# A change to a kernel

A Trainium2 kernel in raw Bass. Each change is traced through the code before it is run; then its result is given, and at the end why.

## The inputs

From the reference program:

~~~python
kernel_name = 'mk_seq_preln_d1_jaxref_r4_45c061'
~~~

The reference program's inputs, by name, type and shape:

~~~text
L0_attn_x: float32 [4, 512, 512]
L0_attn_Wq: float32 [512, 512]
L0_attn_Wk: float32 [512, 512]
L0_attn_Wv: float32 [512, 512]
L0_attn_Wo: float32 [512, 512]
L0_attn_Wg1: float32 [512, 32]
L0_attn_Wg2: float32 [32, 512]
L0_attn_norm_weight: float32 [512]
L0_ffn_gate_W_packed: int32 [4096, 256]
L0_ffn_gate_scales: float32 [4096, 16]
L0_ffn_up_W_packed: int32 [4096, 256]
L0_ffn_up_scales: float32 [4096, 16]
L0_ffn_down_W_packed: int32 [512, 2048]
L0_ffn_down_scales: float32 [512, 128]
~~~

## The kernel

This version passes the check below. Parts that the changes do not touch are left out, as marked.

~~~python
from contextlib import ExitStack
import numpy as np
import concourse.bass as bass
from concourse import mybir
from concourse.alu_op_type import AluOpType as ALU
ACT = mybir.ActivationFunctionType
F32 = mybir.dt.float32
F32R = mybir.dt.float32r
F16 = mybir.dt.float16
I32 = mybir.dt.int32
P = 128
BATCH, SEQ, EMBED = 4, 512, 512
HEADS, HD = 16, 32
MLP = 4096
KT = EMBED // P
CHUNKS = SEQ // P
TILES = BATCH * CHUNKS
QB = 4
BLK = 256
BLOCKS = MLP // BLK
UNITS = 3
PAIRS = 2 * BLOCKS
ROWS = TILES // 2
OPS = 7
A11, S1, A12, A22, S3, S2, S4 = range(OPS)
B11, B21, B22, T1, T2, T3, T4 = range(OPS)
C11, C22, C21, C12 = range(4)
LN_EPS, RMS_EPS = 1e-5, 1e-6
RSQRT_SEED = 1597463007.0
GATE, UP, DOWN = range(UNITS)
# ... lines 31 to 37 stand in the diff
    theta = np.power(f(10000.0), f(-2.0) * np.arange(half, dtype=f) / f(HD)).astype(f)
    ang = np.arange(SEQ, dtype=f)[:, None] * theta[None, :]
    cos, sin = np.cos(ang.astype(np.float64)), np.sin(ang.astype(np.float64))
    rot = np.stack([np.concatenate([cos, cos], 1), np.concatenate([-sin, sin], 1)], 0)
    rot = rot.reshape(2, CHUNKS, P, HD).transpose(2, 0, 1, 3).astype(f)
    lam = -(2.0 ** (-8.0 * (np.arange(HEADS) + 1.0) / HEADS)).astype(f).astype(np.float64)
    i = np.arange(P)
    diff = (i[None, :] - i[:, None]).astype(np.float64)
    mask = np.where(diff[None] >= 0, np.exp(lam[:, None, None] * np.maximum(diff[None], 0)), 0.0)
    mask = mask.reshape(KT, QB, P, P).transpose(2, 1, 0, 3).astype(f)
    decay_q = np.exp(lam[:, None] * (i[None, :] + 1.0)).reshape(KT, QB, P)
    decay_q = np.repeat(decay_q.transpose(1, 0, 2), HD, axis=0).astype(f)
    decay_k = np.exp(lam[None, :] * (P - 1.0 - i[:, None])).astype(f)
    lam_c = np.repeat(np.exp(lam * P).reshape(KT, QB).T, HD, axis=0).astype(f)
# ... lines 52 to 54 left out
def build(nc, x, wq, wk, wv, wo, wg1, wg2, norm_w, packed, scales,
          rot, mask, decay_q, decay_k, lam_c, ident, out):
    ctx = ExitStack()
    with ctx:
# ... lines 59 to 62 left out
        acc = sb("acc", [P, TILES, EMBED])
# ... lines 64 to 70 left out
        ln2 = sb("ln2", [P, TILES, 2])
        r1 = sb("r1", [P, TILES])
        nm1 = sb("nm1", [P, TILES])
        r2 = sb("r2", [P, TILES])
# ... lines 75 to 86 left out
        with ExitStack() as att:
            xn = sb("xn", [P, 512], F32, att)
            xth = sb("xth", [P, KT, P], F32R, att)
# ... lines 90 to 95 left out
            rb = sb("rb", [P, 2, 512], F32, att)
            qa = sb("qa", [P, 2, 512], F32, att)
            xtl = sb("xtl", [P, KT, P], F32R, att)
            kd = sb("kd", [P, 512], F32, att)
            g1s = sb("g1s", [P, KT, 4, HD], F32R, att)
            g2s = sb("g2s", [P, 512], F32R, att)
            g4 = sb("g4", [P, P], F32R, att)
            g4h = sb("g4h", [P, P], F32R, att)
            rotT = sb("rotT", [P, 2, CHUNKS, HD], F32, att)
            qr = sb("qr", [P, 2, 512], F32, att)
            dqT = sb("dqT", [P, KT, P], F32, att)
            qT = sb("qT", [P, KT, P], F32, att)
            kT = sb("kT", [P, KT, P], F32, att)
            maskT = sb("maskT", [P, QB, 512], F32, att)
            vs = sb("vs", [P, 2, 512], F32, att)
            qdT = sb("qdT", [P, KT, P], F32, att)
            st = sb("st", [P, KT, P], F32, att)
            pr = sb("pr", [P, QB, 512], F32, att)
            otl = sb("otl", [P, KT, P], F32R, att)
            nw = sb("nw", [P, KT], F32, att)
            dkT = sb("dkT", [P, HEADS], F32, att)
# ... lines 117 to 124 stand in the diff
        cxa = sb("cxa", [P, 512])
        cxb = sb("cxb", [P, 512])
        xoh1 = sb("xoh1", [P, OPS, 2, 512], F32R)
        xol1 = sb("xol1", [P, OPS, 2, 512], F32R)
        with ExitStack() as att_w:
            w_hi = [sb(f"w_hi{n}", [P, KT, 512], F32R, att_w) for n in range(3)]
            w_lo = [sb(f"w_lo{n}", [P, KT, 512], F32R, att_w) for n in range(3)]
            xst = sb("xst", [P, 2 * OPS * P], F32, att_w)
        xoh0 = sb("xoh0", [P, OPS, 2, 512], F32R)
        xol0 = sb("xol0", [P, OPS, 2, 512], F32R)
        xoh, xol = [xoh0, xoh1], [xol0, xol1]
        w_hi.append(wo_h)
        w_lo.append(wo_l)
        x_stage = [xst[:]] + 4 * [ws[:].rearrange("p a s m -> p (a s m)"), stg[:]]
        def x1_group(k):
            return X1_ORDER[k // 4], 2 * (k % 4), min(2, OPS - 2 * (k % 4)), x_stage[k // 4]
        bank = [ctx.enter_context(nc.psum_tensor(f"bank{n}", [P, 512], F32)) for n in range(8)]
        BQ, BK, BS, BV, BO = bank[0], bank[1], bank[2:6], bank[6], bank[7]
# ... lines 143 to 147 left out
        s_x = [sem(f"s_x{b}") for b in range(BATCH)]
# ... lines 149 to 153 left out
        s_g2 = sem("s_g2")
# ... lines 155 to 160 left out
        s_ghi = sem("s_ghi")
        s_glo = sem("s_glo")
# ... lines 163 to 165 left out
        s_ntl = sem("s_ntl")
# ... lines 167 to 170 left out
        xt_ps, xt_hi, xt_lo = sem("xt_ps"), sem("xt_hi"), sem("xt_lo")
        qk_ps, g1_ps, v_ps, gate_ps = sem("qk_ps"), sem("g1_ps"), sem("v_ps"), sem("gate_ps")
        g_hi, g_lo = sem("g_hi"), sem("g_lo")
        qk_silu = sem("qk_silu")
        v_sb, gate_tanh = sem("v_sb"), sem("gate_tanh")
        rope_a, rope_b, rope_c = sem("rope_a"), sem("rope_b"), sem("rope_c")
        kd_done = sem("kd_done")
# ... lines 178 to 198 left out
        NT = 11
        def batches(eng, body, passage):
            for b in range(BATCH):
                for c in range(CHUNKS - 2 * (b == BATCH - 1)):
                    body(b, c)
            passage()
        def near_end(b, c, ahead):
            return isinstance(b, int) and b * CHUNKS + c + ahead >= TILES
        def at_start(b, c):
            return isinstance(b, int) and b == 0 and c == 0
        def wait(eng, signal, count):
            if not isinstance(count, int) or count > 0:
                eng.wait_ge(signal, count)
        def kvs(b, c):
            return b * (CHUNKS - 1) + c
        block = ctx.enter_context(nc.Block())
        @block.sync
        def _(sp):
            xv = x.rearrange("b (c p) d -> p (b c) d", p=P)
            w_view = [w.rearrange("(k p) n -> p k n", p=P) for w in (wq, wk, wv, wo)]
            def load_x(b):
                sp.dma_start(acc[:, 4 * b:4 * b + 4, :], xv[:, 4 * b:4 * b + 4, :]
                             ).then_inc(s_x[b], 16)
            def load_w(n, slot):
                for h in range(2):
                    sp.dma_start(w_in[:, slot, 1024 * h:1024 * h + 1024]
                                 .rearrange("p (k n) -> p k n", k=2),
                                 w_view[n][:, 2 * h:2 * h + 2, :]).then_inc(s_w[n][h], 16)
            for t in range(2):
# ... lines 228 to 237 stand in the diff
            sp.wait_ge(s_wlo, 2)
            load_w(3, 0)
            sp.dma_start(dqT[:], decay_q).then_inc(s_tab, 16)
            sp.dma_start(dkT[:], decay_k).then_inc(s_tab, 16)
            sp.dma_start(lamT[:], lam_c).then_inc(s_tab, 16)
            sp.dma_start(maskT[:], mask.rearrange("p r g t -> p r (g t)")).then_inc(s_tab, 16)
            for b in range(2, BATCH):
                load_x(b)
            def load_unit(q, u):
                k = q * UNITS + u
                wait(sp, dq_bits, 5 * k)
                sp.dma_start(pk, packed[bass.ds(k, 1), :, :].rearrange("a p w -> p (a w)")
                             ).then_inc(s_pk, 16)
                wait(sp, dq_f, k)
                src = scales[bass.ds(k, 1), :, :].rearrange("a r w -> (a r) w")
                sp.dma_start(sc, src.unsqueeze(1).broadcast_to([8, 16, 512])
# ... lines 254 to 256 left out
            sp.wait_ge(x1t_ps, 4 * ROWS)
            with sp.Fori(1, BLOCKS) as q:
# ... lines 259 to 261 left out
            for t in range(TILES):
                sp.wait_ge(y_add, ROWS * (PAIRS - 2) + t + 1)
                sp.dma_start(ov[:, t, :], acc[:, t, :]).then_inc(s_out, 16)
            sp.wait_ge(s_out, 16 * TILES)
        @block.scalar
        def _(act):
            A = nc.scalar.activation
            act.dma_start(idt[:], ident).then_inc(s_id, 16)
            act.dma_start(g1_in, wg1.rearrange("(k p) n -> p k n", p=P)).then_inc(s_g1, 16)
            def weight_hi(n, slot, h):
                act.wait_ge(s_w[n][h], 16)
                A(w_hi[n][:, 2 * h:2 * h + 2, :],
                  w_in[:, slot, 1024 * h:1024 * h + 1024].rearrange("p (k n) -> p k n", k=2),
                  ACT.Copy).then_inc(s_whi, 1)
            def wo_hi():
                act.wait_ge(s_nw, 16)
                for h in range(2):
                    act.wait_ge(s_w[3][h], 16)
                for k in range(KT):
                    A(w_hi[3][:, k, :], w_in[:, 0, 512 * k:512 * k + 512], ACT.Copy,
                      scale=nw[:, k:k + 1]).then_inc(s_whi, 1)
            def norm1(t, ln):
                act.wait_ge(s_r1, ln)
                act.wait_ge(xt_ps, t)
                A(xn[:], acc[:, bass.ds(t, 1), :].rearrange("p a d -> p (a d)"), ACT.Identity,
                  bias=nm1[:, bass.ds(t, 1)], scale=r1[:, bass.ds(t, 1)]).then_inc(xn_done, 1)
            def xt_hi_(t):
                act.wait_ge(xt_ps, t + 1)
                if t == 1:
# ... lines 291 to 296 stand in the diff
                act.wait_ge(g1_ps, t + 1)
                act.wait_ge(gate_ps, t)
                A(g4h[96:128, :], BS[3][96:128, 0:P], ACT.Copy)
                A(g4[0:96, :], BS[3][0:96, 0:P], ACT.Copy).then_inc(g_hi, 1)
            def silu_qk(t):
                act.wait_ge(qk_ps, t + 1)
                if not (isinstance(t, int) and t == 0):
                    act.wait_ge(rope_c, t)
                A(qa[:, 0, :], BQ[:], ACT.Silu)
                A(qa[:, 1, :], BK[:], ACT.Silu).then_inc(qk_silu, 1)
            def v_copy(t, par):
                act.wait_ge(v_ps, t + 1)
                if not (isinstance(t, int) and t < 2):
                    act.wait_ge(o_ps, t - 1)
                A(vs[:, par, :], BV[:], ACT.Copy).then_inc(v_sb, 1)
            def tanh_gate(t):
                act.wait_ge(gate_ps, t + 1)
                act.wait_ge(xg_done, t)
                A(tg[:], BS[3][:], ACT.Tanh, scale=0.5).then_inc(gate_tanh, 1)
            def ot_copy(t):
                act.wait_ge(o_ps, t + 1)
                act.wait_ge(on_done, t)
                A(xg[:], BO[:], ACT.Copy).then_inc(oT_sb, 1)
            def square(t):
                act.wait_ge(xg_done, t + 1)
                act.wait_ge(ot_ps, t)
                A(sq[:], xg[:], ACT.Square).then_inc(sq_done, 1)
            def ot_hi_(t):
                act.wait_ge(ot_ps, t + 1)
                act.wait_ge(wo_ps, t)
                A(oth[:], BO[:].rearrange("p (k t) -> p k t", k=KT), ACT.Copy).then_inc(ot_hi, 1)
            def wide_hi(k, n, dst, piece):
                act.wait_ge(s_sum, 4 * n + 4)
                A(dst[:, piece, :, :], ws[:, piece, :, :], ACT.Copy).then_inc(dq_hi, 1)
            def down_hi(k, piece):
                act.wait_ge(dq_f, k + 1)
                A(wdh[:, piece, :].rearrange("p (s m) -> p s m", s=4), ws[:, piece, 0:4, :],
                  ACT.Copy).then_inc(dq_hi, 1)
            act.wait_ge(s_id, 16)
            A(tg[:, 0:1], idt[:, 0:1], ACT.Silu)
            weight_hi(0, 0, 0)
            norm1(0, 1)
            weight_hi(0, 0, 1)
            xt_hi_(0)
            weight_hi(1, 1, 0)
            weight_hi(1, 1, 1)
            norm1(1, 1)
            weight_hi(2, 2, 0)
# ... lines 345 to 360 stand in the diff
                act.wait_ge(x1t_ps, g + 1)
                A(xoh[p][:, op:op + n, :, P * j:P * j + P],
                  BX[g][:, 0:2 * n * P].rearrange("p (o a t) -> p o a t", o=n, a=2), ACT.Copy
                  ).then_inc(x1t_hi, 1)
            def qk_copies(t):
                act.wait_ge(qkt_ps, t + 1)
                act.wait_ge(score_ps, QB * t)
                A(qT[:], BS[0][:].rearrange("p (k t) -> p k t", k=KT), ACT.Copy).then_inc(qt_sb, 1)
                A(kT[:], BS[1][:].rearrange("p (k t) -> p k t", k=KT), ACT.Copy).then_inc(kt_sb, 1)
            def tile(b, c):
                t = CHUNKS * b + c
                if not at_start(b, c):
                    tanh_gate(t)
# ... lines 374 to 384 stand in the diff
                    wo_hi()
                ot_copy(t)
                square(t)
                if t == 1:
                    norm1(t + 3, 3)
                if t in UNIT_PARTS:
                    for piece in range(2):
                        if t == UNIT_PARTS[DOWN]:
                            down_hi(DOWN, piece)
                        else:
                            u = UNIT_PARTS.index(t)
                            wide_hi(u, u, wuh if u else wgh, piece)
            def copy(dst, src, signal):
                A(dst, src[:], ACT.Copy).then_inc(signal, 1)
            def gelu_of(n, src):
                A(hx[n][:], src[:], ACT.Gelu_apprx_tanh).then_inc(h_gelu[n], 1)
            def high_of(n, pair):
                act.wait_ge(h_prod[n], pair + 1)
                A(hh[n][:], hx[n][:], ACT.Copy).then_inc(h_hi[n], 1)
            def x1(first, last):
                for g in range(first, last + 1):
                    x1t_hi_(g)
            def passage():
# ... lines 408 to 411 left out
                gate_low(t)
# ... lines 413 to 460 left out
            def pair(q, p):
                P_ = 2 * q + p
                ready = isinstance(q, int) and q == 0
                last = isinstance(q, int) and q == BLOCKS - 1
# ... lines 465 to 517 left out
        def _(dve):
            V = nc.vector
            def newton(steps, v, n, r, base, scale, eps):
                vv, tt = nt_v[:, 0:n], nt_t[:, 0:n]
                k = [0]
                def done(ins):
                    k[0] += 1
                    ins.then_inc(steps, 1)
                    dve.wait_ge(steps, base + k[0])
                done(V.tensor_scalar(vv, v, scale, eps, ALU.mult, ALU.add))
                done(V.tensor_scalar(r.bitcast(I32), vv.bitcast(I32), -0.5, RSQRT_SEED,
                                     ALU.mult, ALU.add))
                for _ in range(3):
                    done(V.scalar_tensor_tensor(out=tt, in0=r, scalar=-0.5, in1=r,
                                                op0=ALU.mult, op1=ALU.mult))
                    done(V.tensor_tensor(tt, tt, vv, ALU.mult))
                    done(V.scalar_tensor_tensor(out=r, in0=tt, scalar=1.5, in1=r,
                                                op0=ALU.add, op1=ALU.mult))
                assert k[0] == NT
            def stats(first, last):
                for t in range(first, last):
                    V.bn_stats(bst1[:, t, :], acc[:, t, :]).then_inc(s_bn1, 1)
            def stats_r(first, last, turn):
                for t in range(first, last):
                    dve.wait_ge(s_bn1, t + 1)
                    V.bn_aggr(ln1[:, t, :], bst1[:, t, :]).then_inc(s_ln1, 1)
                dve.wait_ge(s_ln1, last)
                rows = slice(first, last)
                newton(s_ntl, ln1[:, rows, 1], last - first, r1[:, rows], NT * turn, 1.0, LN_EPS)
                for t in range(first, last, CHUNKS):
                    rows = slice(t, min(t + CHUNKS, last))
                    V.scalar_tensor_tensor(out=nm1[:, rows], in0=ln1[:, rows, 0], scalar=-1.0,
                                           in1=r1[:, rows], op0=ALU.mult, op1=ALU.mult
                                           ).then_inc(s_r1, 1)
            def weight_lo(n, slot, h):
                dve.wait_ge(s_whi, 2 * n + h + 1)
                V.tensor_tensor(w_lo[n][:, 2 * h:2 * h + 2, :],
                                w_in[:, slot, 1024 * h:1024 * h + 1024]
                                .rearrange("p (k n) -> p k n", k=2),
                                w_hi[n][:, 2 * h:2 * h + 2, :].bitcast(F32),
                                ALU.subtract).then_inc(s_wlo, 1)
            def wo_lo():
                dve.wait_ge(s_nw, 16)
                for k in range(KT):
                    dve.wait_ge(s_whi, 6 + k + 1)
                    V.scalar_tensor_tensor(out=w_lo[3][:, k, :],
                                           in0=w_in[:, 0, 512 * k:512 * k + 512],
                                           scalar=nw[:, k:k + 1], in1=w_hi[3][:, k, :].bitcast(F32),
                                           op0=ALU.mult, op1=ALU.subtract).then_inc(s_wlo, 1)
            def xt_lo_(t):
                dve.wait_ge(xt_hi, t + 1)
                if t == 1:
# ... lines 570 to 575 stand in the diff
                dve.wait_ge(g_hi, t + 1)
                V.tensor_tensor(g4[96:128, :], BS[3][96:128, 0:P], g4h[96:128, :].bitcast(F32),
                                ALU.subtract).then_inc(g_lo, 1)
            def gated(t):
                dve.wait_ge(ob_ps, t + 1)
                dve.wait_ge(gate_tanh, t + 1)
                dve.wait_ge(on_done, t)
                V.scalar_tensor_tensor(out=xg[:], in0=tg[:], scalar=1.0, in1=BS[2][:],
                                       op0=ALU.add, op1=ALU.mult).then_inc(xg_done, 1)
            def normed(t):
                dve.wait_ge(sq_done, t + 1)
                V.tensor_reduce(ms[:], sq[:].rearrange("p (h d) -> p h d", d=HD),
                                mybir.AxisListType.X, ALU.add).then_inc(ms_done, 1)
                dve.wait_ge(ms_done, t + 1)
                newton(s_nt, ms[:], HEADS, rr[:], NT * t, 1.0 / HD, 4 * RMS_EPS)
                V.tensor_tensor(sq[:].rearrange("p (h d) -> p h d", d=HD),
                                xg[:].rearrange("p (h d) -> p h d", d=HD),
                                rr[:].unsqueeze(2).broadcast_to([P, HEADS, HD]),
                                ALU.mult).then_inc(on_done, 1)
            def ot_lo_(t):
                dve.wait_ge(ot_hi, t + 1)
                V.tensor_tensor(otl[:], BO[:].rearrange("p (k t) -> p k t", k=KT),
                                oth[:].bitcast(F32), ALU.subtract).then_inc(ot_lo, 1)
            def add_x1(t):
                dve.wait_ge(wo_ps, t + 1)
                row = acc[:, bass.ds(t, 1), :].rearrange("p a d -> p (a d)")
# ... lines 602 to 621 left out
                V.tensor_tensor(nib, nib, pk, ALU.bitwise_or).then_inc(dq_bits, 1)
            def unit_scale(k):
                dve.wait_ge(dq_bits, 5 * k + 5)
                dve.wait_ge(s_sc, 16 * k + 16)
                wait(dve, dq_lo, 2 * k)
                V.scalar_tensor_tensor(out=ws[:, :, 0:4, :].rearrange("p a s m -> p a (s m)"),
                                       in0=nib.bitcast(F16).rearrange("p (w a) -> p a w", a=2),
                                       scalar=16384.0,
                                       in1=sc.unsqueeze(1).broadcast_to([P, 2, 512]),
                                       op0=ALU.mult, op1=ALU.mult).then_inc(dq_f, 1)
            def stats2(n):
                first, last = LN2_ROWS[n], LN2_ROWS[n + 1]
                rows = slice(first, last)
                dve.wait_ge(bst_done, last)
# ... lines 636 to 642 stand in the diff
                                       ).then_inc(s_r2, 1)
            def rope_of(b, c, t, ct):
                flat = "p a (h d) -> p (a h) d"
                dve.wait_ge(qk_silu, t + 1)
                dve.wait_ge(qkt_ps, t)
                if b is not None:
                    dve.wait_ge(kd_done, kvs(b, min(c + 1, CHUNKS - 1)))
                V.tensor_tensor(qr[:].rearrange(flat, d=HD), qa[:].rearrange(flat, d=HD),
                                rotT[:, 0, ct, :].unsqueeze(1).broadcast_to([P, 2 * HEADS, HD]),
                                ALU.mult).then_inc(rope_a, 1)
            V.memset(st[:], 0.0).then_inc(s_st0, 1)
            dve.wait_ge(s_xt0, 32)
            stats(0, 2)
            stats_r(0, 2, 0)
            weight_lo(0, 0, 0)
            xt_lo_(0)
            weight_lo(0, 0, 1)
            weight_lo(1, 1, 0)
            weight_lo(1, 1, 1)
            weight_lo(2, 2, 0)
            dve.wait_ge(s_ghi, 1)
# ... lines 664 to 682 stand in the diff
                dve.wait_ge(o_ps, t)
                V.tensor_tensor(qdT[:], BS[0][:].rearrange("p (k t) -> p k t", k=KT), dqT[:],
                                ALU.mult).then_inc(qd_sb, 1)
            def masked(t):
                for r in range(QB):
                    dve.wait_ge(score_ps, QB * t + r + 1)
                    V.tensor_tensor(pr[:, r, :], BS[r][:], maskT[:, r, :],
                                    ALU.mult).then_inc(prob_sb, 1)
            def state(b, c, src):
                dve.wait_ge(kv_ps, kvs(b, c) + 1)
                if c:
                    dve.wait_ge(st_scaled, b * (CHUNKS - 2) + c)
                else:
                    dve.wait_ge(inter_ps, b * (CHUNKS - 1))
                for r in range(QB):
                    rows, cols = slice(32 * r, 32 * r + 32), slice(32 * r, 32 * r + 32)
                    kv = src[rows, :].rearrange("p (g n) -> p g n", g=KT)[:, :, cols]
                    if c:
                        ins = V.tensor_tensor(st[rows, :, cols], st[rows, :, cols], kv, ALU.add)
                    else:
                        ins = V.tensor_copy(st[rows, :, cols], kv)
                ins.then_inc(st_done, 1)
            def x1t_lo_(g):
                i, op, n, _ = x1_group(g)
                p, j = i // 4, i % 4
                dve.wait_ge(x1t_hi, g + 1)
                if g == 2:
                    dve.wait_ge(x1t_ps, 4)
                if g == 19:
                    dve.wait_ge(wo_ps, TILES)
                part = (slice(None), slice(op, op + n), slice(None), slice(P * j, P * j + P))
                V.tensor_tensor(xol[p][part],
                                BX[g][:, 0:2 * n * P].rearrange("p (o a t) -> p o a t", o=n, a=2),
                                xoh[p][part].bitcast(F32), ALU.subtract).then_inc(x1t_lo, 1)
            def tile(b, c):
                t = CHUNKS * b + c
# ... lines 719 to 731 stand in the diff
                    add_x1(t - 1)
                if at_start(b, c):
                    wo_lo()
                if t == 1:
                    stats_r(4, 8, 2)
# ... lines 737 to 751 stand in the diff
                    stats2(1)
                if t in UNIT_BITS:
                    unit_bits(UNIT_BITS.index(t))
                if t in UNIT_SCALE:
                    unit_scale(UNIT_SCALE.index(t))
                gated(t)
                if c < CHUNKS - 1:
                    state(b, c, BV)
            def add_y(pair, rows, j):
                dve.wait_ge(y_ps, ROWS * pair + j + 1)
                row = acc[:, ROWS * rows + j, :]
                V.tensor_tensor(row, row, BY[j % 2][:], ALU.add).then_inc(y_add, 1)
            def add_y_last(j):
                dve.wait_ge(y_ps, ROWS * (PAIRS - 1) + j + 1)
                row = acc[:, ROWS + j, :]
# ... lines 767 to 772 left out
            def low_of(n, pair):
                dve.wait_ge(h_hi[n], pair + 1)
                V.tensor_tensor(hl[n][:], hx[n][:], hh[n][:].bitcast(F32), ALU.subtract
# ... lines 776 to 788 left out
            def x1(first, last):
                for g in range(first, last + 1):
                    x1t_lo_(g)
            def passage():
# ... lines 793 to 795 left out
                gate_low(t)
                ot_lo_(s - 1)
                rope_of(BATCH - 1, s % CHUNKS, t, t % CHUNKS)
# ... lines 799 to 806 left out
                state(BATCH - 1, s % CHUNKS, BS[0])
# ... lines 808 to 845 left out
            def pair(q, p):
                P_ = 2 * q + p
                ready = isinstance(q, int) and q == 0
                last = isinstance(q, int) and q == BLOCKS - 1
# ... lines 850 to 907 left out
        def _(pool):
            def rope_b_(t, c):
# ... lines 910 to 912 left out
                for s in range(2):
                    ins = nc.gpsimd.tensor_tensor(
                        rb[:].rearrange(half, s=2, d=HD // 2)[:, :, s, :],
                        qa[:].rearrange(half, s=2, d=HD // 2)[:, :, 1 - s, :],
                        rotT[:, 1, c, 16 * s:16 * s + 16].unsqueeze(1)
                        .broadcast_to([P, 2 * HEADS, HD // 2]), ALU.mult)
# ... lines 919 to 921 left out
                nc.gpsimd.tensor_tensor(qr[:], qr[:], rb[:], ALU.add).then_inc(rope_c, 1)
            def decay_k_(b, c, t):
                pool.wait_ge(rope_c, t + 1)
                pool.wait_ge(kv_ps, kvs(b, c))
                nc.gpsimd.tensor_tensor(kd[:].rearrange("p (h d) -> p h d", d=HD),
                                        qr[:, 1, :].rearrange("p (h d) -> p h d", d=HD),
                                        dkT[:].unsqueeze(2).broadcast_to([P, HEADS, HD]),
                                        ALU.mult).then_inc(kd_done, 1)
            def scaled(b, c):
                pool.wait_ge(inter_ps, kvs(b, c))
                pool.wait_ge(st_done, kvs(b, c))
                nc.gpsimd.tensor_tensor(st[:], st[:], lamT[:].unsqueeze(2)
                                        .broadcast_to([P, KT, P]), ALU.mult
# ... lines 935 to 937 left out
            def unit_sums(k, n):
                pool.wait_ge(dq_f, k + 1)
                n4 = 4 * n
                nc.gpsimd.tensor_tensor(part(S3), part(A11), part(S1), ALU.subtract
# ... lines 942 to 945 left out
                nc.gpsimd.tensor_tensor(part(S2), part(S1), part(A11), ALU.subtract
                                        ).then_inc(s_sum, 1)
                pool.wait_ge(s_sum, n4 + 3)
                nc.gpsimd.tensor_tensor(part(S4), part(A12), part(S2), ALU.subtract
                                        ).then_inc(s_sum, 1)
            def wide_lo(k, hi, lo):
                for piece in range(2):
                    pool.wait_ge(dq_hi, 2 * k + piece + 1)
                    nc.gpsimd.tensor_tensor(lo[:, piece, :, :], ws[:, piece, :, :],
                                            hi[:, piece, :, :].bitcast(F32), ALU.subtract
                                            ).then_inc(dq_lo, 1)
            def down_lo(k):
                for piece in range(2):
                    pool.wait_ge(dq_hi, 2 * k + piece + 1)
                    nc.gpsimd.tensor_tensor(wdl[:, piece, :].rearrange("p (s m) -> p s m", s=4),
                                            ws[:, piece, 0:4, :],
                                            wdh[:, piece, :].bitcast(F32)
# ... lines 963 to 969 stand in the diff
            def x1_sums(n):
                i, src = X1_ORDER[n], x_stage[n]
                p, j = i // 4, i % 4
                ta, tb = ROWS * p + j, ROWS * p + 4 + j
                def x(op):
                    return src[:, 256 * op:256 * op + 256]
                def half(t, h):
                    return acc[:, t, 256 * h:256 * h + 256].rearrange("p (m n) -> p n m", n=2)
                if n:
                    pool.wait_ge(dq_lo, 2 * UNITS)
                if n >= 3:
                    pool.wait_ge(x1t_ps, 4 * n - 4)
                pool.wait_ge(s_r2, (1, 1, 1, 1, 2, 3, 3, 4)[i])
                for t, h, op in ((ta, 0, B11), (ta, 1, B21), (tb, 0, T4), (tb, 1, B22)):
                    nc.gpsimd.tensor_scalar(x(op).rearrange("p (n m) -> p n m", n=2), half(t, h),
                                            r2[:, t:t + 1], nm2[:, t:t + 1], ALU.mult, ALU.add
# ... lines 986 to 988 left out
                nc.gpsimd.tensor_tensor(x(T1), x(T4), x(B11), ALU.subtract).then_inc(xs_done, 1)
                nc.gpsimd.tensor_tensor(x(T3), x(B22), x(T4), ALU.subtract).then_inc(xs_done, 1)
                pool.wait_ge(xs_done, done + 1)
                nc.gpsimd.tensor_tensor(x(T2), x(B22), x(T1), ALU.subtract).then_inc(xs_done, 1)
                pool.wait_ge(xs_done, done + 3)
                nc.gpsimd.tensor_tensor(x(T4), x(B21), x(T2), ALU.subtract).then_inc(xs_done, 1)
            def tile(b, c):
                t = CHUNKS * b + c
                rope_b_(t + 1, (c + 1) % CHUNKS)
                if c == CHUNKS - 1:
                    decay_k_(b + 1, 0, t + 1)
                if 1 <= c < CHUNKS - 1:
                    scaled(b, c)
                if c + 1 < CHUNKS - 1:
                    decay_k_(b, c + 1, t + 1)
                if t in UNIT_SCALE[:2]:
                    unit_sums(UNIT_SCALE.index(t), UNIT_SCALE.index(t))
                if t == UNIT_PARTS[GATE]:
                    wide_lo(GATE, wgh, wgl)
                if t == UNIT_PARTS[UP]:
                    wide_lo(UP, wuh, wul)
                if t == UNIT_PARTS[DOWN]:
# ... lines 1011 to 1013 left out
            def passage():
                rope_b_(TILES - 1, CHUNKS - 1)
                scaled(BATCH - 1, CHUNKS - 2)
# ... lines 1017 to 1019 left out
            def pair(q, p):
                ready = isinstance(q, int) and q == 0
                last = isinstance(q, int) and q == BLOCKS - 1
# ... lines 1023 to 1032 left out
        def _(pe):
            def split3(dst, ws, xs, start, stop):
                (w_h, w_l), (x_h, x_l) = ws, xs
                pe.matmul(dst, w_h, x_h, start=start, stop=False)
                pe.matmul(dst, w_h, x_l, start=False, stop=False)
                return pe.matmul(dst, w_l, x_h, start=False, stop=stop)
            def project(dst, n, halves=None, x=(xth, xtl)):
                for k in range(KT):
                    if halves and k in (0, 2):
                        pe.wait_ge(halves[0], halves[1] + k // 2)
                    ins = split3(dst[:], (x[0][:, k, :], x[1][:, k, :]),
                                 (w_hi[n][:, k, :], w_lo[n][:, k, :]), k == 0, k == KT - 1)
                return ins
            def transposes(dst, src):
                for k in range(KT):
                    ins = pe.transpose(dst[:, P * k:P * k + P], src[:, P * k:P * k + P], idt[:])
                return ins
# ... lines 1050 to 1055 stand in the diff
                transposes(BV, xn).then_inc(xt_ps, 1)
            def qk_transpose(t):
                pe.wait_ge(rope_c, t + 1)
                transposes(BS[0], qr[:, 0, :])
                transposes(BS[1], qr[:, 1, :]).then_inc(qkt_ps, 1)
            def q_ready(t):
                pe.wait_ge(xt_hi, t + 1)
                pe.wait_ge(xt_lo, t + 1)
                pe.wait_ge(qk_silu, t)
            def q_part(k, x=(xth, xtl)):
                split3(BQ[:], (x[0][:, k, :], x[1][:, k, :]), (w_hi[0][:, k, :], w_lo[0][:, k, :]),
                       k == 0, k == KT - 1)
            def x_of(t):
                return (oth, otl) if t == 1 else (xth, xtl)
            def k_project(t):
                pe.wait_ge(qk_silu, t)
                if not (isinstance(t, int) and t < 3):
                    pe.wait_ge(x1_done, t - 2)
                first = isinstance(t, int) and t == 0
                project(BK, 1, (s_wlo, 3) if first else None, x_of(t)).then_inc(qk_ps, 1)
# ... lines 1076 to 1084 left out
            def v_project(t):
                first = isinstance(t, int) and t == 0
                project(BV, 2, (s_wlo, 5) if first else None, x_of(t)).then_inc(v_ps, 1)
            def gate2(t):
                pe.wait_ge(g_lo, t + 1)
                pe.wait_ge(prob_sb, QB * t)
                pe.matmul(BS[3][:], g4[:], g2s[:], start=True, stop=True).then_inc(gate_ps, 1)
            def o_transpose(t):
                pe.wait_ge(on_done, t + 1)
                transposes(BO, sq).then_inc(ot_ps, 1)
            def o_ready(t):
                pe.wait_ge(ot_lo, t + 1)
                if not (isinstance(t, int) and t == 0):
# ... lines 1098 to 1109 left out
            def inter():
                for g in range(KT):
                    ins = pe.matmul(BO[:, P * g:P * g + P], st[:, g, :], qdT[:, g, :],
                                    start=(g == 0), stop=False, skip_group_check=True)
                ins.then_inc(inter_ps, 1)
            def intra(t, c):
                pe.wait_ge(prob_sb, QB * t + QB)
                for g in range(KT):
                    for r in range(QB):
                        h = QB * g + r
                        ins = pe.matmul(BO[HD * r:HD * r + HD, P * g:P * g + P],
                                        vs[:, c % 2, HD * h:HD * h + HD],
                                        pr[:, r, P * g:P * g + P],
# ... lines 1123 to 1136 left out
            def x1(first, last):
                for g in range(first, last + 1):
# ... lines 1139 to 1149 left out
                    w_h, w_l = w[0][:, a, slot, :], w[1][:, a, slot, :]
                    x_h, x_l = xoh[p][:, op, a, :], xol[p][:, op, a, :]
                    pe.matmul(dst[:], w_h, x_h, start=start and a == 0, stop=False,
                              skip_group_check=True)
                    pe.matmul(dst[:], w_h, x_l, start=False, stop=False, skip_group_check=True)
                    ins = pe.matmul(dst[:], w_l, x_h, start=False, stop=a == 1,
                                    skip_group_check=True)
                ins.then_inc(signal, 1)
            def gate(dst, slot, p, op, start):
                product(dst, (wgh, wgl), slot, p, op, start, g_ps)
            def up(dst, slot, p, op, start):
                product(dst, (wuh, wul), slot, p, op, start, u_ps)
            def cleared(n):
                for _ in range(n):
# ... lines 1164 to 1170 stand in the diff
            for _ in range(2):
                pe.matmul(cleared_bank[:], st[:, 0, :], st[:].rearrange("p k t -> p (k t)"),
                          start=True, stop=True)
            pe.wait_ge(s_wlo, 1)
            q_ready(0)
            for k in range(KT):
                if k == 2:
                    pe.wait_ge(s_wlo, 2)
                q_part(k)
            k_project(0)
            x_transpose(1)
# ... lines 1182 to 1200 stand in the diff
                v_project(t + 1)
                if not at_start(b, c):
                    o_transpose(t - 1)
                pe.wait_ge(qt_sb, t + 1)
                pe.wait_ge(kt_sb, t + 1)
                pe.wait_ge(qd_sb, t + 1)
                if not at_start(b, c):
                    pe.wait_ge(xg_done, t)
# ... lines 1209 to 1215 stand in the diff
                        q_part(k)
                else:
                    pe.wait_ge(qk_silu, t + 2)
                    if t == 1:
                        pe.wait_ge(s_wlo, 10)
                    o_ready(t - 1)
                    for k in range(KT):
                        o_part(k, BK)
                if c:
                    pe.wait_ge(st_done, kvs(b, c))
                    inter()
                intra(t, c)
                if c < CHUNKS - 1:
                    pe.wait_ge(v_sb, t + 1)
                    pe.wait_ge(xt_lo, t + 3)
                    kv_product(b, c, BV)
                if at_start(b, c):
                    gate2(1)
                    o_back(0)
                    return
                if c < CHUNKS - 1:
                    o_back(t)
                q_ready(t + 2)
                for k in range(KT):
                    if c == CHUNKS - 1 and k == 2:
                        o_back(t)
                    q_part(k)
                gate2(t + 1)
            def passage():
                s, t, b = TILES - 2, TILES - 1, BATCH - 1
                c = t % CHUNKS
                qk_transpose(s)
# ... lines 1248 to 1263 left out
                pe.wait_ge(v_sb, t + 1)
# ... lines 1265 to 1267 left out
                gate2(t)
# ... lines 1269 to 1280 left out
                qk_transpose(t)
# ... lines 1282 to 1358 left out
            def pair(q, p):
                P_ = 2 * q + p
                ready = isinstance(q, int) and q == 0
                def rows(*js):
# ... lines 1363 to 1399 left out
                rows(0)
                pe.wait_ge(g_copy, 3 * P_ + 3)
                gate(GA, A22, p, T4, False)
                rows(1)
                pe.wait_ge(g_sum, 3 * P_ + 2)
                gate(GC, S4, p, B22, False)
                rows(2, 3)
# ... lines 1407 to 1410 left out
                rows(4)
                wait(pe, h_prod[C11], P_)
                up(UB, A12, p, B21, True)
                rows(5)
                pe.wait_ge(u_copy, 3 * P_ + 1)
                up(UA, S2, p, T2, False)
                rows(6)
                wait(pe, h_prod[C12], P_)
                up(UC, S1, p, T1, True)
                rows(7)
# ... lines 1421 to 1449 left out
def lay_out(inputs):
# ... lines 1451 to 1456 left out
    return {
        "x": inputs["L0_attn_x"], "wq": inputs["L0_attn_Wq"], "wk": inputs["L0_attn_Wk"],
        "wv": inputs["L0_attn_Wv"], "wo": inputs["L0_attn_Wo"], "wg1": inputs["L0_attn_Wg1"],
        "wg2": inputs["L0_attn_Wg2"], "norm_w": inputs["L0_attn_norm_weight"].reshape(KT, P).T,
# ... lines 1461 to 1476 left out
~~~

## The check

Each version is built for the chip and then run in the instruction-level simulator with its race detector on. The run must end, and the outputs must be finite and agree with the reference within bounds. A version can fail by a data race, a semaphore race, a deadlock, NaN or inf, wrong values, a read of memory that it has not written, or a refusal by the build. The simulator fills memory that was never written with NaN and refuses most reads of bytes that still belong to an earlier tile.

## Change 1, to the kernel above

~~~diff
--- before.py
+++ after.py
@@ -31,7 +31,7 @@
 LN2_ROWS = (0, 8, 13, 15, 16)
 X1_ORDER = (2, 0, 1, 3, 4, 5, 6, 7)
 X1_BANKS = (0, 6, 1, 0, 6, 1, 0, 6, 1, 0, 6, 1, 0, 6, 1, 0, 5, 2, 5, 2, 5, 7, 5, 7, 5, 7, 5, 7, 5, 7, 5, 6)
-UNIT_BITS, UNIT_SCALE, UNIT_PARTS = (3, 6, 9), (5, 7, 10), (6, 8, 11)
+UNIT_BITS, UNIT_SCALE, UNIT_PARTS = (5, 7, 9), (6, 8, 10), (7, 9, 11)
 def shape_constants():
     f = np.float32
     half = HD // 2
@@ -117,8 +117,8 @@
             lamT = sb("lamT", [P, KT], F32, att)
             ms = sb("ms", [P, HEADS], F32, att)
             rr = sb("rr", [P, HEADS], F32, att)
-            g1_in = rb[:, 1, 0:KT * HD].rearrange("p (k d) -> p k d", k=KT)
-            g2_in = rb[:, 0, :]
+            g1_in = pr[:, 1, 0:KT * HD].rearrange("p (k d) -> p k d", k=KT)
+            g2_in = pr[:, 0, :]
         hx = [sb(f"hx{n}", [P, 512]) for n in range(4)]
         hh = [sb(f"hh{n}", [P, 512], F32R) for n in range(4)]
         hl = [sb(f"hl{n}", [P, 512], F32R) for n in range(4)]
@@ -228,10 +228,10 @@
                 sp.dma_start(acc[:, t, :], xv[:, t, :]).then_inc(s_xt0, 16)
             load_w(0, 0)
             load_w(1, 1)
+            sp.dma_start(g2_in, wg2.unsqueeze(0).broadcast_to([4, HD, 512])).then_inc(s_g2, 16)
+            sp.dma_start(acc[:, 2:CHUNKS, :], xv[:, 2:CHUNKS, :]).then_inc(s_x[0], 16)
             load_w(2, 2)
-            sp.dma_start(g2_in, wg2.unsqueeze(0).broadcast_to([4, HD, 512])).then_inc(s_g2, 16)
             sp.dma_start(rotT[:], rot).then_inc(s_rot, 16)
-            sp.dma_start(acc[:, 2:CHUNKS, :], xv[:, 2:CHUNKS, :]).then_inc(s_x[0], 16)
             load_x(1)
             sp.dma_start(nw[:], norm_w).then_inc(s_nw, 16)
             sp.wait_ge(s_whi, 2)
@@ -291,6 +291,11 @@
                     A(oth[:], BO[:].rearrange("p (k t) -> p k t", k=KT), ACT.Copy
                       ).then_inc(xt_hi, 1)
                     return
+                if t == 2:
+                    act.wait_ge(v_ps, 1)
+                    A(xth[:], BO[:].rearrange("p (k t) -> p k t", k=KT), ACT.Copy
+                      ).then_inc(xt_hi, 1)
+                    return
                 act.wait_ge(v_ps, t)
                 A(xth[:], BV[:].rearrange("p (k t) -> p k t", k=KT), ACT.Copy).then_inc(xt_hi, 1)
             def gate_low(t):
@@ -345,16 +350,15 @@
             act.wait_ge(s_g1, 16)
             A(g1s[:], g1_in.unsqueeze(2).broadcast_to([P, KT, 4, HD]), ACT.Copy).then_inc(s_ghi, 1)
             weight_hi(2, 2, 1)
+            act.wait_ge(s_g2, 16)
+            A(g2s[:], g2_in, ACT.Copy).then_inc(s_ghi, 1)
             xt_hi_(1)
             silu_qk(0)
             gate_low(0)
-            act.wait_ge(s_g2, 16)
-            A(g2s[:], g2_in, ACT.Copy).then_inc(s_ghi, 1)
+            norm1(2, 2)
             v_copy(0, 0)
             tanh_gate(0)
-            norm1(2, 2)
             silu_qk(1)
-            gate_low(1)
             def x1t_hi_(g):
                 i, op, n, _ = x1_group(g)
                 p, j = i // 4, i % 4
@@ -374,11 +378,13 @@
                 qk_copies(t)
                 if not at_start(b, c):
                     silu_qk(t + 1)
-                    gate_low(t + 1)
+                gate_low(t + 1)
+                if at_start(b, c):
+                    xt_hi_(2)
                 v_copy(t + 1, (c + 1) % 2)
                 if not at_start(b, c):
                     ot_hi_(t - 1)
-                xt_hi_(t + 2)
+                    xt_hi_(t + 2)
                 if not near_end(b, c, 3) and t != 1:
                     norm1(t + 3, 2 if t == 0 else 3 if t < 5 else 4 if t < 9 else 5)
                 if t == 0:
@@ -570,6 +576,10 @@
                     V.tensor_tensor(otl[:], BO[:].rearrange("p (k t) -> p k t", k=KT),
                                     oth[:].bitcast(F32), ALU.subtract).then_inc(xt_lo, 1)
                     return
+                if t == 2:
+                    V.tensor_tensor(xtl[:], BO[:].rearrange("p (k t) -> p k t", k=KT),
+                                    xth[:].bitcast(F32), ALU.subtract).then_inc(xt_lo, 1)
+                    return
                 V.tensor_tensor(xtl[:], BV[:].rearrange("p (k t) -> p k t", k=KT),
                                 xth[:].bitcast(F32), ALU.subtract).then_inc(xt_lo, 1)
             def gate_low(t):
@@ -636,7 +646,7 @@
                 for t in range(first, last):
                     V.bn_aggr(ln2[:, t, :], bst1[:, t, :]).then_inc(ln2_done, 1)
                 dve.wait_ge(ln2_done, last)
-                newton(s_ntl, ln2[:, rows, 1], last - first, r2[:, rows], NT * (5 + n), 1.0,
+                newton(s_ntl, ln2[:, rows, 1], last - first, r2[:, rows], NT * (4 + n), 1.0,
                        LN_EPS)
                 V.scalar_tensor_tensor(out=nm2[:, rows], in0=ln2[:, rows, 0], scalar=-1.0,
                                        in1=r2[:, rows], op0=ALU.mult, op1=ALU.mult
@@ -664,19 +674,18 @@
             V.tensor_tensor(g1s[:, :, 2, :], g1_in, g1s[:, :, 2, :].bitcast(F32),
                             ALU.subtract).then_inc(s_glo, 1)
             weight_lo(2, 2, 1)
+            dve.wait_ge(s_ghi, 2)
+            V.tensor_tensor(g2s[32:64, :], g2_in[32:64, :], g2s[32:64, :].bitcast(F32),
+                            ALU.subtract).then_inc(s_glo, 1)
             dve.wait_ge(s_x[0], 16)
             stats(2, 4)
             stats_r(2, 4, 1)
             xt_lo_(1)
             gate_low(0)
-            dve.wait_ge(s_ghi, 2)
-            V.tensor_tensor(g2s[32:64, :], g2_in[32:64, :], g2s[32:64, :].bitcast(F32),
-                            ALU.subtract).then_inc(s_glo, 1)
             dve.wait_ge(s_rot, 16)
             rope_of(None, 0, 0, 0)
             dve.wait_ge(s_x[1], 16)
             stats(4, 8)
-            gate_low(1)
             dve.wait_ge(s_tab, 16 * 4)
             def decayed_q(t):
                 dve.wait_ge(qt_sb, t + 1)
@@ -719,13 +728,12 @@
                 if not at_start(b, c):
                     normed(t - 1)
                 decayed_q(t)
-                if not at_start(b, c):
-                    gate_low(t + 1)
+                gate_low(t + 1)
+                if at_start(b, c):
+                    xt_lo_(2)
                 rope_of(b, c, t + 1, (c + 1) % CHUNKS)
                 if not at_start(b, c):
                     ot_lo_(t - 1)
-                else:
-                    xt_lo_(2)
                 masked(t)
                 if not at_start(b, c):
                     xt_lo_(t + 2)
@@ -737,15 +745,11 @@
                 if t == 2:
                     dve.wait_ge(s_x[2], 16)
                     stats(8, 12)
+                if t == 3:
+                    dve.wait_ge(s_x[3], 16)
+                    stats(12, 16)
                 if t == 4:
-                    stats_r(8, 12, 3)
-                if t == 5:
-                    dve.wait_ge(s_x[3], 16)
-                    stats(12, 14)
-                if t == 7:
-                    stats(14, 16)
-                if t == 8:
-                    stats_r(12, 16, 4)
+                    stats_r(8, 16, 3)
                 if t == 11:
                     stats2(0)
                 if t == 13:
@@ -963,7 +967,6 @@
                                             .rearrange("p (s m) -> p s m", s=4), ALU.subtract
                                             ).then_inc(dq_lo, 1)
             pool.wait_ge(s_rot, 16)
-            pool.wait_ge(s_glo, 2)
             rope_b_(0, 0)
             pool.wait_ge(s_tab, 16 * 4)
             decay_k_(0, 0, 0)
@@ -1050,6 +1053,10 @@
             def x_transpose(t):
                 pe.wait_ge(xn_done, t + 1)
                 if isinstance(t, int) and t == 1:
+                    transposes(BO, xn).then_inc(xt_ps, 1)
+                    return
+                if isinstance(t, int) and t == 2:
+                    pe.wait_ge(xt_lo, 2)
                     transposes(BO, xn).then_inc(xt_ps, 1)
                     return
                 pe.wait_ge(v_sb, t)
@@ -1164,7 +1171,7 @@
                     pe.matmul(BV[:], st[:, 0, :], st[:].rearrange("p k t -> p (k t)"),
                               start=True, stop=True)
             pe.wait_ge(s_st0, 1)
-            cleared(4)
+            cleared(6)
             pe.wait_ge(s_id, 16)
             x_transpose(0)
             cleared_bank = BO
@@ -1182,19 +1189,21 @@
             pe.wait_ge(s_glo, 1)
             gate1(0)
             v_project(0)
-            pe.wait_ge(s_glo, 2)
-            gate2(0)
             q_ready(1)
             for k in range(KT):
                 q_part(k, x_of(1))
+            pe.wait_ge(s_glo, 2)
+            gate2(0)
             def tile(b, c):
                 t = CHUNKS * b + c
                 if not at_start(b, c):
                     qk_transpose(t)
                 k_project(t + 1)
+                if at_start(b, c):
+                    x_transpose(2)
+                    qk_transpose(t)
                 gate1(t + 1)
                 if at_start(b, c):
-                    qk_transpose(t)
                     pe.wait_ge(v_sb, 1)
                 else:
                     pe.wait_ge(st_done, kvs(b, c))
@@ -1209,7 +1218,8 @@
                 pe.wait_ge(g_lo, t + 2)
                 for g in range(KT):
                     scores(g)
-                x_transpose(t + 2)
+                if not at_start(b, c):
+                    x_transpose(t + 2)
                 if at_start(b, c):
                     q_ready(2)
                     for k in range(KT):
~~~

### Trace

1. Hunks in order.
- `UNIT_BITS, UNIT_SCALE, UNIT_PARTS` move to (5,7,9), (6,8,10), (7,9,11).
- `g1_in`, `g2_in` become views of `pr` instead of `rb`.
- SP moves the `g2_in` and `acc[:, 2:CHUNKS]` loads ahead of `load_w(2, 2)`.
- ACT `xt_hi_` gains a `t == 2` case: reads `BO`, waits `v_ps` 1.
- ACT prologue: the `g2s` copy and `norm1(2, 2)` move earlier; `gate_low(1)` goes.
- ACT tile 0: `gate_low(1)`, `xt_hi_(2)`, then `v_copy(1, 1)`.
- DVE `xt_lo_` gains a `t == 2` case on `BO`.
- `stats2` base becomes `NT * (4 + n)`.
- DVE prologue: `g2s` low part earlier, `gate_low(1)` removed.
- DVE tile: `gate_low(t + 1)` always, `xt_lo_(2)` before `rope_of`; stats 12 to 16 at t=3, `stats_r(8, 16, 3)` at t=4.
- Pool loses `wait_ge(s_glo, 2)`.
- PE `x_transpose(2)` targets `BO`, waiting `xt_lo` 2; `cleared(6)`; `gate2(0)` after the q parts; tile 0 runs `x_transpose(2)` and `qk_transpose(0)` before `gate1(1)`, and the later `x_transpose(t + 2)` is skipped there.

2. Unit schedule. DVE bits(0) t=5, scale(0) t=6; Pool sums(0) t=6, `wide_lo(GATE)` t=7; ACT `wide_hi(0)` t=7 waits `s_sum` 4. DVE scale(1) t=8 waits `dq_lo` 2, met by Pool t=7. Sums(1) t=8, parts(1) t=9, `dq_lo` 4 before scale(2) at t=10. ACT t=9 depends on `gated(9)`, which precedes DVE tile 10. No cycle appears. Unit 2 keeps 9, 10, 11. Closed by `wait(dve, dq_lo, 2 * k)`.

3. `g1_in`, `g2_in` in `pr`. Who next writes `pr`? `masked(0)` on DVE. ACT reads of both views end by `s_ghi` 2, and DVE now waits `s_ghi` 2 before the `g2s` subtraction; DVE's own reads precede `masked(0)`, with DVE's waits for its own later `s_bn1`, `s_ln1` and `s_ntl` increments in `stats_r(2, 4, 1)` between. `pr` is declared before the views. The dropped Pool wait protected `rb`, which no longer holds weights. The loads are ordered by `s_g1` and `s_g2`. Closed.

4. Statistics. Newton bases: turns 0, 1, 2, 3 use 0 to 43 increments of `s_ntl`; `stats2(0)` begins at 44 = `NT * 4`. The constant matches. `s_r1` reaches 1, 2, 3, then `range(8, 16, 4)` gives 4 and 5. `norm1` for rows 8 to 11 waits 4, for rows 12 to 15 waits 5. `s_bn1` reaches 16 at t=3, before `stats_r` waits 9 to 16. Newton with n=8 fits scratch that serves `HEADS` = 16. Stats of rows 12 to 15 read `acc` after `s_x[3]` 16, a load whose printed SP waits need only early weight work. Closed.

5. Prologue progress. PE: `x_transpose(1)` gives `xt_ps` 2, `v_project(0)` gives `v_ps` 1, `q_ready(1)` needs `xt_hi` 2, `xt_lo` 2, `qk_silu` 1. ACT supplies `xt_hi_(1)` and `silu_qk(0)` without needing `gate2(0)`. ACT `gate_low(0)` needs `g1_ps` 1 and DVE supplies `g_lo` 1. ACT `norm1(2, 2)` waits `s_r1` 2 and `xt_ps` 2, so `xn` is free. `tanh_gate(0)` gets `gate_ps` 1 from `gate2(0)`. `silu_qk(1)` needs `qk_ps` 2 (PE tile 0) and `rope_c` 1. No cycle.

6. `BO` for row 2. Does `x_transpose(2)` overwrite row 1's transpose while it is read? It has `pe.wait_ge(xt_lo, 2)`, and `xt_lo_(1)` itself waited `xt_hi` 2, so both readers are done. `xth` is rewritten after `v_ps` 1; readers of row 0 on PE end with `v_project(0)`, and the Trainium skill's TensorE page says matmuls complete in program order. Row 1 is read from `oth`/`otl`. `xtl` is rewritten after `xt_hi` 3, which follows that same wait. The next `BO` writer, `intra(0, 0)`, comes after `q_ready(2)`, which waits `xt_lo` 3. Closed by that wait.

7. Tile 0 gates. `qk_transpose(0)` then `gate1(1)`; ACT does `qk_copies(0)` then `gate_low(1)`; DVE does `decayed_q(0)` then `gate_low(1)`. `scores` follows waits on `qd_sb`, `kt_sb`, `g_lo` 2. The body of `gate1` is left out, so its guard against `tanh_gate(0)` cannot be read; its place after `gate2(0)` and `k_project(1)` is retained. No cycle arises.

8. `BV` in tile 0. The removed `x_transpose(2)` path carried `pe.wait_ge(v_sb, t)` with t=2. What did that wait also protect? PE writes `BV` in `v_project(1)` (`v_ps` 2). ACT `v_copy(1, 1)` reads all of `BV` into `vs[:, 1, :]` and raises `v_sb` to 2. PE then reaches `kv_product(0, 0, BV)`, which overwrites `BV`. The printed waits before it are `pe.wait_ge(v_sb, t + 1)`, here 1, and `pe.wait_ge(xt_lo, t + 3)`, here 3.
 - `v_sb` 1 is `v_copy(0, 0)`, not `v_copy(1, 1)`.
 - `xt_lo` 3 formerly implied `xt_ps` 3, a transpose issued after `v_sb` 2. Now row 2's transpose is issued after `xn_done` 3 and `xt_lo` 2 only, before `v_project(1)`. ACT runs `xt_hi_(2)` before `v_copy(1, 1)`, so `xt_lo` 3 says nothing of that copy.

9. Can another chain order it? Between `v_project(1)` and `kv_product`, PE waits: `qt_sb` 1, `kt_sb` 1, `qd_sb` 1, `g_lo` 2 (all from ACT work before `v_copy(1, 1)` or from DVE after it), `q_ready(2)` with `qk_silu` 2 (the last ACT prologue step), and `prob_sb` 4. DVE reaches `masked(0)` through `rope_of`, waiting `qk_silu` 2, `qkt_ps` 1, `kd_done` 1, then `score_ps`; none comes from `v_copy(1, 1)`. Pool's `decay_k_(0, 0, 0)` depends on `rope_c` 1. The body of `kv_product` is left out; its callers place the `v_sb` wait outside it, in both `tile` and `passage`, so the visible code orders nothing here. By the PSUM page of the Trainium skill, a TensorE write and a ScalarE read on one bank and quadrant must be kept apart by a semaphore.

10. Other tiles. For t=1, `x_transpose(3)` waits `v_sb` 3 before writing `BV`, then `kv_product(0, 1)` waits `xt_lo` 4. The middle trip t=5 uses `v_sb` 7 likewise. The last batch's passage waits `v_sb` 16 and uses `BS[0]` for its state. Only tile 0 loses the order.

11. Weighing. Units, statistics, weight views and the `BO` route close. The remaining fault is PE's overwrite of `BV` by `kv_product(0, 0)` against ACT's `v_copy(1, 1)`. In time the copy probably comes first, since scores, masking and intra stand between, so values may well be right; the missing order is what a race detector would report. The doubt lies in the omitted `kv_product` body. The forecast is a data race on `BV`.

Verdict before the run: it fails with a data race (chance of passing: 22 in 100).

### Result

The version failed with a data race.

~~~text
PsumBankConflict: PSUM bank conflict (core 0): PE WRITE(bank6) and the earlier Activation READ(bank6) both use PSUM bank 6, partitions 0-31, and nothing orders them: the earlier instruction is Activation instruction #30 and engine PE is only synchronized with Activation instructions through #29.
Prior Instruction I-238 : ACT Activation wait:S[v_ps]>=2 out=[dt.float32@vs_set+512:[[1024, 128], [1, 512]]] in=[dt.float32@bank6_set:[[512, 128], [1, 512]], 0, 1, 0] func=ActivationFunctionType.Copy  update:S[v_sb]++1
Current Instruction I-3640 :  PE Matmult wait:S[kd_done]>=1 out=[dt.float32@bank6_set:[[512, 128], [1, 128]]] in=[dt.float32@vs_set:[[1024, 128], [1, 128]], dt.float32@kd_set:[[512, 128], [1, 128]]] start_tensor_calc=True stop_tensor_calc=True tile_size=(128, 128) tile_position=(0, 0) 
~~~

## Trying a fix

Steps 8 and 9 found it: bank6 is `BV`, the unordered read is `v_copy(1, 1)` (`v_ps` 2), and the matmul is in `kv_product(0, 0, BV)`. One repair is to make PE wait for `v_sb` 2 there; raising the existing wait does so.

~~~diff
--- before.py
+++ after.py
@@ -1237,5 +1237,5 @@
                 intra(t, c)
                 if c < CHUNKS - 1:
-                    pe.wait_ge(v_sb, t + 1)
+                    pe.wait_ge(v_sb, t + 2)
                     pe.wait_ge(xt_lo, t + 3)
                     kv_product(b, c, BV)
~~~

`v_sb` 2 follows the copy that reads `BV`. That copy needs `v_project(1)` and work ahead of it on ACT, all fed before `kv_product(0, 0, BV)`, so no cycle arises. Later tiles already wait for `v_sb` `t + 2` in `x_transpose(t + 2)`, so the higher count adds nothing there. The remaining risk is a second conflict behind the first, perhaps around the left-out `gate1` body or the moved units; a pass is more likely. Chance of passing: 85 in 100.

The patched version passed the check.

The pass confirms that PE's wait for `v_sb` 2 restores the missing order, and the check found no second fault; the patched version was not run on a chip. The patch cures the fault. It gives up only the freedom of `kv_product(0, 0, BV)` to start before the second copy ends; later tiles already waited for that count. The change stays whole, though no run tested its hunks alone.

## Why change 1 failed

The rule comes from the Trainium skill's PSUM page: a TensorE write and a ScalarE read of one bank and quadrant need a semaphore between them. Before the change, the wait for `v_sb` 2 in tile 0's `x_transpose(2)` stood on PE ahead of `kv_product` and covered the copy. The page says simultaneous access raises `PSUM_COLLISION`. Whether these two would overlap on a chip was not tested: scores, masking and intra stand between, so harm is possible but not shown.

The trace in hindsight. Step 8 decided it: the removed wait for `v_sb` 2 and the ACT order `xt_hi_(2)` before `v_copy(1, 1)`. Step 9 left the body of `kv_product` open, and the message shows that no hidden wait covered the copy. Its words "in both `tile` and `passage`" rest partly on left-out lines: passage's `v_sb` wait is printed, its `kv_product` call is not. Step 7 left the body of `gate1` unread; the patched version, which differs from the failing one only in the `v_sb` count, passed, which settles that doubt for the simulator. The trace named no second fault.

To carry over. When an instruction moves or changes its PSUM bank, list the semaphore waits that its engine no longer makes at the old place and check whether any later instruction on that engine relied on them, a later writer of the old bank above all. Here the later write's own `v_sb` count covered the previous copy and not the latest one.
